# A change to a kernel

A Trainium2 kernel in Tile. Each change is traced through the code before it is run; then its result is given, and at the end why.

## The inputs

From the reference program:

~~~python
kernel_name = 'mk_gnn_resnorm_d4_gnn_r8_b444d9'
~~~

The reference program's inputs, by name, type and shape:

~~~text
x: float32 [12500, 128]
src: int32 [200000]
dst: int32 [200000]
edge_attr_32: float32 [200000, 32]
edge_attr_32_n2: float32 [200000, 32]
edge_attr_50: float32 [200000, 50]
edge_type_16: int32 [200000]
edge_weight: float32 [200000]
L0_gnn_fw1: float32 [50, 128]
L0_gnn_fb1: float32 [128]
L0_gnn_fw2: float32 [128, 128]
L0_gnn_fb2: float32 [128]
L0_gnn_aw1: float32 [128, 128]
L0_gnn_ab1: float32 [128]
L0_gnn_aw2: float32 [128, 128]
L0_gnn_ab2: float32 [128]
L0_gnn_ow1: float32 [128, 128]
L0_gnn_ob1: float32 [128]
L0_gnn_ow2: float32 [128, 128]
L0_gnn_ob2: float32 [128]
L2_gnn_W1: float32 [128, 128]
L2_gnn_b1: float32 [128]
L2_gnn_W2: float32 [128, 128]
L2_gnn_b2: float32 [128]
L3_gnn_weight: float32 [8, 128, 128]
L3_gnn_comp: float32 [16, 8]
L3_gnn_attn_w1: float32 [320, 128]
L3_gnn_attn_b1: float32 [128]
L3_gnn_attn_w2: float32 [128, 1]
L3_gnn_attn_b2: float32 [1]
L3_gnn_update: float32 [128, 128]
~~~

## The kernel

This version passes the check below. Parts that the changes do not touch are left out, as marked.

~~~python
from contextlib import ExitStack
import concourse.bass as bass
import concourse.tile as tile
from concourse import mybir
from concourse.masks import make_identity
from concourse._compat import with_exitstack
F32 = mybir.dt.float32
BF16 = mybir.dt.bfloat16
I32 = mybir.dt.int32
AF = mybir.ActivationFunctionType
OP = mybir.AluOpType
AX = mybir.AxisListType
PSUM = bass.MemoryType.PSUM
DRAM = bass.MemoryType.DRAM
P = 128
N = 12500
D = 128
E = 200000
NB = 98
NP = NB * P
NW = NP + P
GE = 512
J = GE // P
NG = -(-E // GE)
EP = NG * GE
T = NG * J
NDF = 50
AHEAD = 3
HALF = 24
K = 4
ZF = 18
AC = 64
RL = 8
# ... lines 34 to 40 stand in the diff
NBASIS = 8
DE = 32
class Consts:
    def __init__(self, nc, pool):
        self.ident = pool.tile([P, P], F32, name="ident")
        make_identity(nc, self.ident)
        self.row = pool.tile([P, P], F32, name="row")
        nc.gpsimd.iota(self.row, pattern=[[1, P]], base=0, channel_multiplier=0,
                       allow_small_or_imprecise_dtypes=True)
        self.nodes = pool.tile([P, NB + 1], F32, name="nodes")
        nc.gpsimd.iota(self.nodes, pattern=[[P, NB + 1]], base=0, channel_multiplier=1,
                       allow_small_or_imprecise_dtypes=True)
        self.ones = pool.tile([P, P], F32, name="ones")
        nc.vector.memset(self.ones, 1.0)
        self.one_b = pool.tile([P, 1], BF16, name="one_b")
        nc.vector.memset(self.one_b, 1.0)
        self.eps = pool.tile([P, 1], F32, name="eps")
        nc.vector.memset(self.eps, EPS)
        self.zero = pool.tile([P, 1], F32, name="zero_c")
        nc.vector.memset(self.zero, 0.0)
        self.before = pool.tile([P, P], BF16, name="before")
        nc.vector.tensor_scalar(self.before, self.row, self.nodes[:, 0:1], None, op0=OP.is_lt)
def bcast(ap, n, parts=P):
    return bass.AP(tensor=ap.tensor, offset=ap.offset, ap=[[0, parts], [1, n]])
def column(ap, n):
    return bass.AP(tensor=ap.tensor, offset=ap.offset, ap=[[1, n], [1, 1]])
def blocks(ap):
    return ap.rearrange("(b p) d -> p b d", p=P)
def by_partition(ap):
    return ap[:NP].rearrange("(p b) d -> p b d", p=P)
def groups_of(n, step):
    return [(a, min(step, n - a)) for a in range(0, n, step)]
def load_const(nc, pool, ap, shape, name, queue=None):
    t = pool.tile(shape, F32, name=name)
    (queue or nc.sync).dma_start(t, ap)
    return t
def most_node(g):
    return N * ((g + AHEAD) * GE / E) ** 2
def last_group_of(b):
    g = 0
    while most_node(g + 1) < P * b - 0.5:
        g += 1
    return g
def least_group_of(b):
    return min(NG - 1, -(-int(E * (P * b / N) ** 0.5) // GE) + AHEAD)
def dense_plan():
    def degree(e):
        return E * E / (2 * N * max(e, 1))
    def columns(c):
        for k in (4, 2, 1, 0):
            inner, edges = (HW - 1) * degree((c + max(k, 1)) * P), k * P or P // 2
# ... lines 92 to 95 left out
    for _ in range(HBATCHES):
        first, units = c * P, []
        while (k := columns(c)) is not None:
            e = c * P + (0 if k else P // 2)
            if N * (e * e - first * first) / E ** 2 + 4.5 * (e - first) ** 0.5 / degree(e) + 1 > HS - HW:
# ... lines 101 to 115 left out
HK = HB * HS // P
HBLOCKS = int(N * (HC * P / E) ** 2 - 20) // P
class Edges:
    def __init__(self, tc, c, i, pool):
        self.nc, self.c, self.i = tc.nc, c, i
        self.at = pool.tile([P, T], I32, name="at")
        self.drel = pool.tile([P, T], F32, name="drel")
        self.base = pool.tile([1, NG], I32, name="base")
        self.fits = pool.tile([1, 1], I32, name="fits")
        self.dense_at = pool.tile([P, HC], F32, name="dense_at")
        self.dense_key = pool.tile([P, HC], F32, name="dense_key")
        self.dense_lo = pool.tile([P, HC], F32, name="dense_lo")
        self.dense_w = pool.tile([P, HC], F32, name="dense_w")
        self.dense_base = pool.tile([1, UNITS], I32, name="dense_base")
        self.dense_off = pool.tile([1, UNITS], I32, name="dense_off")
    def load_more(self, pool, queue):
        self.w = pool.tile([P, T], F32, name="wgt")
        queue.dma_start(self.w, self.i["w_c"])
        self.rel = pool.tile([P, T], I32, name="rel")
        queue.dma_start(self.rel, self.i["rel_c"])
    def steps(self, wk, ps):
        nc, c, i = self.nc, self.c, self.i
        def one(tag):
            return wk.tile([P, 1], F32, name=tag, tag=tag)
        def by_group(tag):
            return ps.tile([P, NG], F32, name=tag, tag=tag)
        src = wk.tile([P, T], I32, name="src_in")
        dst = wk.tile([P, T], I32, name="dst_in")
        over = wk.tile([P, T], F32, name="over")
        fits_f = wk.tile([1, 1], F32, name="fits_f")
        nc.sync.dma_start(dst, i["dst_c"])
        nc.sync.dma_start(self.base, i["dst_r"][:, 0:1].rearrange("g o -> o g"))
        flat = i["dst_r"].rearrange("g e -> (g e)")
        for k, a, n, u, m in KINDS:
            of = flat[a * P:(a + n) * P].rearrange("(u e) -> u e", u=m)[:, 0:1]
            nc.sync.dma_start(self.dense_base[:, u:u + m], of.rearrange("u o -> o u"))
        nc.sync.dma_start(src, i["src_c"])
        nc.sync.dma_start(self.dense_w, i["w_c"][:, :HC])
        late = wk.tile([1, NG], F32, name="late")
        nc.gpsimd.iota(late, pattern=[[1, NG]], base=AHEAD, channel_multiplier=0,
                       allow_small_or_imprecise_dtypes=True)
        yield
        base = wk.tile([1, NG], F32, name="base_f")
        nc.vector.tensor_copy(base, self.base)
        pb = by_group("pb")
        nc.tensor.matmul(pb, c.ones[0:1, :], base, start=True, stop=True)
        step = wk.tile([1, NG], F32, name="step")
        nc.vector.memset(step, float(P))
        nc.vector.tensor_tensor(step[:, :NG - 1], base[:, 1:], base[:, :NG - 1], op=OP.subtract)
        px = by_group("px")
        nc.tensor.matmul(px, c.ones[0:1, :], step, start=True, stop=True)
        yield
        first = wk.tile([1, UNITS], F32, name="first_f")
        nc.vector.tensor_copy(first, self.dense_base)
        of_half = wk.tile([1, HC, 2], F32, name="of_half")
        of_batch = wk.tile([1, UNITS], F32, name="of_batch")
        for k, a, n, u, m in KINDS:
            nc.vector.tensor_copy(of_half[:, a:a + n, :].rearrange("o c h -> o (c h)").rearrange("o (u k) -> o u k", u=m),
                                  first[:, u:u + m, None].to_broadcast([1, m, 2 * n // m]))
        half = wk.tile([1, 2, P], F32, name="half")
        nc.vector.memset(half, 0.0)
        for h in range(2):
            nc.vector.memset(half[:, h, h * (P // 2):(h + 1) * (P // 2)], 1.0)
        pu = by_group("pu")[:, :HC]
        for h in range(2):
            nc.tensor.matmul(pu, half[:, h, :], of_half[:, :, h], start=h == 0, stop=h == 1)
        yield
        for batch in DENSE:
            a = UNIT[batch[0][0]]
            n = sum(1 if k else 2 for _, k in batch)
            nc.vector.tensor_copy(of_batch[:, a:a + n], first[:, a:a + 1].to_broadcast([1, n]))
        nc.vector.tensor_tensor(of_batch, first, of_batch, op=OP.subtract)
        nc.vector.tensor_copy(self.dense_off, of_batch)
        far, near = wk.tile([1, 1], F32, name="far"), wk.tile([1, 1], F32, name="near")
        nc.vector.tensor_reduce(far, of_batch, axis=AX.X, op=OP.max)
        nc.vector.tensor_reduce(near, of_batch, axis=AX.X, op=OP.min)
        nc.vector.tensor_scalar(far, far, float(HS - HW), None, op0=OP.is_le)
        nc.vector.scalar_tensor_tensor(far, near, 0.0, far, op0=OP.is_ge, op1=OP.mult)
        yield
        nc.vector.tensor_tensor(self.drel.rearrange("p (g j) -> p g j", j=J),
                                dst.rearrange("p (g j) -> p g j", j=J),
                                pb[:, :, None].to_broadcast([P, NG, J]), op=OP.subtract)
        yield
        most, least, good = one("most"), one("least"), one("good")
        nc.vector.tensor_reduce(most, self.drel, axis=AX.X, op=OP.max)
        yield
        whole, rest = E // P, E % P
        nc.vector.tensor_reduce(least, self.drel[:, :whole], axis=AX.X, op=OP.min)
# ... lines 204 to 207 left out
        nc.vector.tensor_tensor(over.rearrange("p (g j) -> p g j", j=J),
                                self.drel.rearrange("p (g j) -> p g j", j=J),
                                px[:, :, None].to_broadcast([P, NG, J]), op=OP.subtract)
# ... lines 211 to 221 left out
        pg = by_group("pb")
        nc.tensor.matmul(pg[0:1, 0:1], good, c.ones[:, 0:1], start=True, stop=True)
# ... lines 224 to 231 left out
        nc.vector.scalar_tensor_tensor(self.at, src, float(NB), hi, op0=OP.mult, op1=OP.add)
# ... lines 233 to 235 left out
        nc.vector.scalar_tensor_tensor(late, late, N * (GE / E) ** 2, base, op0=OP.mult, op1=OP.is_ge)
# ... lines 237 to 239 left out
        nc.vector.scalar_tensor_tensor(few, base[:, gs:gs + 1], P * HALF - 0.5, few, op0=OP.is_ge, op1=OP.mult)
        nc.vector.scalar_tensor_tensor(few, base[:, GH:GH + 1], P * HBLOCKS - 0.5, few, op0=OP.is_ge, op1=OP.mult)
# ... lines 242 to 244 left out
def gather(nc, pool, table, idx, name="xg"):
# ... lines 246 to 251 left out
def one_hot(nc, c, pool, at, dtype, width=P, name="oh"):
    oh = pool.tile([P, J, width], dtype, name=name)
# ... lines 254 to 265 left out
class Sums:
    def __init__(self, nc, pool, tag, one_bank=False):
        self.nc, self.pool, self.tag, self.n, self.one_bank = nc, pool, tag, 0, one_bank
        self.bank = pool.tile([P, 4, P], F32, name="pa", tag=tag, bufs=1) if one_bank else None
    def of(self, x, oh):
        if self.n % 4 == 0 and not self.one_bank:
            self.bank = self.pool.tile([P, 4, P], F32, name="pa", tag=self.tag)
        pa = self.bank[:, self.n % 4, :]
        self.n += 1
        for j in range(J):
            self.nc.tensor.matmul(pa, x[:, j, :], oh[:, j, :], start=j == 0, stop=j == J - 1)
        return pa
class Bases:
    def __init__(self, engine, row, name, most=NP - 1):
        self.engine, self.row, self.name, self.most, self.of, self.n = engine, row, name, most, {}, 0
# ... lines 281 to 290 left out
def add_window(nc, acc, pa, bases, g, width=P):
    to = acc[:, bass.ds(bases[g], width)]
    nc.vector.tensor_add(to, to, pa)
# ... lines 294 to 304 left out
    nc.vector.tensor_tensor(to, off, at, op=OP.add)
# ... lines 306 to 312 left out
def fill_zero(zero, acc, queue, part=None):
    flat = acc.rearrange("(p r) d -> p (r d)", p=P)
    step = NW // ZF
    for k in range(ZF) if part is None else (part,):
        queue.dma_start(flat[:, k * step:(k + 1) * step], zero)
# ... lines 318 to 346 left out
def kernel_body(ctx: ExitStack, tc: tile.TileContext, i, out):
    nc = tc.nc
    consts = ctx.enter_context(tc.tile_pool(name="consts", bufs=1))
    dram = ctx.enter_context(tc.tile_pool(name="dram", bufs=1, space=DRAM))
# ... lines 351 to 359 left out
    counts, weights = (dram.tile([HBATCHES * P, NB * HS], F32, name=f"dense_{n}") for n in ("counts", "weights"))
# ... lines 361 to 390 left out
    xp = ctx.enter_context(tc.tile_pool(name="xp", bufs=1))
# ... lines 392 to 462 left out
    with tc.manual_schedule(), tc.tile_pool(name="n0", bufs=3) as wk, tc.tile_pool(name="prep", bufs=1) as fp, \
            tc.tile_pool(name="prep_ps", bufs=1, space=PSUM) as eps, tc.tile_pool(name="n0p", bufs=2, space=PSUM) as ps:
# ... lines 465 to 467 left out
    def finish_steps(last_step, first, apart, lowest=0, apart_from=0, ready=0):
        at, free, early = {}, first, list(range(apart_from))
        for b in reversed(range(apart_from, NB)):
            last = NG - 1 - max(lowest, last_group_of(b)) + last_step
            while early and max(free, ready) + apart <= last:
                free = at[early.pop()] = max(free, ready)
                free += apart
            free = at[b] = max(free, last)
            free += apart
        for b in reversed(early):
            at[b] = free = max(free, ready)
            free += apart
        return at
    class Blocks:
        def __init__(self, starts):
            self.todo = {}
            self.starts = starts
        def stage(self, after, f):
            for b, s in self.starts.items():
                self.todo.setdefault(s + after, []).append((f, b))
        def run(self, s):
            for f, b in self.todo.pop(s, ()):
                f(b)
        @property
        def end(self):
            return max(self.todo, default=-1)
    def moments(pool, xb):
        st = pool.tile([P, 6], F32, name="st", tag="st")
        nc.vector.bn_stats(st, xb)
        mv = pool.tile([P, 2], F32, name="mv", tag="mv")
        nc.vector.bn_aggr(mv, st)
        return mv
    def root(pool, mv):
        rs = pool.tile([P, 1], F32, name="rs", tag="rs")
        nc.scalar.activation(rs, mv[:, 1:2], AF.Sqrt, bias=c.eps)
        return rs
    def normed(pool, xb, mv, rs):
        nc.vector.reciprocal(rs, rs)
        off = pool.tile([P, 1], F32, name="off1", tag="off1")
        nc.vector.scalar_tensor_tensor(off, mv[:, 0:1], -1.0, rs, op0=OP.mult, op1=OP.mult)
# ... lines 508 to 522 stand in the diff
        return table.rearrange("(b p) f -> p b f", p=P)[:, r * HB:(r + 1) * HB, h * HS:(h + n) * HS]
    def layers_0_and_1(wk, small, dn, ps):
        low_groups = least_group_of(HALF)
        low_blocks = -(-int(most_node(low_groups - 1) + P + 1) // P)
        dense = dn.tile([P, NB, HS], F32, name="dense", tag="dense", bufs=1)
        nc.vector.memset(dense, 0.0)
        zero = acc[:, :NW // ZF]
        nc.sync.dma_start(upper[NP:], zero[:, :D])
        fill = [(a, k) for a in sums for k in range(ZF)]
        fixed = ps.tile([P, 4, P], F32, name="fixed", tag="fixed", bufs=1)
        before = fixed[:, 3, :]
        nc.vector.tensor_copy(before, c.before)
        group_sums = Sums(nc, ps, "pa", one_bank=True)
        first_bases = Bases(nc.vector, ed.base, "first")
        def big(tag, bufs=3, dtype=F32, shape=None):
            return wk.tile(shape or [P, J, P], dtype, name=tag, tag=tag, bufs=bufs)
# ... lines 539 to 551 stand in the diff
        def b_add(b):
            xb = x[:, b, :]
            nc.vector.scalar_tensor_tensor(xb, xb, 2.0, fixed[:, 1, :], op0=OP.mult, op1=OP.add)
            nc.vector.tensor_add(xb, xb, w.ob2)
            bst[b]["mv"] = moments(small, xb)
        def b_root(b):
            bst[b]["rs"] = root(small, bst[b]["mv"])
        def b_norm(b):
            normed(small, x[:, b, :], bst[b].pop("mv"), bst[b].pop("rs"))
        def b_store(b):
            if b >= HALF:
                nc.sync.dma_start(row_block(upper, b), x[:, b, :])
            if b < low_blocks:
                nc.sync.dma_start(row_block(lower, b), x[:, b, :])
        for after, f in ((11, b_store), (8, b_norm), (7, b_root), (6, b_add), (4, b_out), (3, b_silu),
                         (1, b_hidden), (0, b_copy)):
            blk.stage(after, f)
        deg_row = acc[0:1, :]
        win_bases = Bases(nc.sync, ed.base, "second")
        deg_bases = Bases(nc.vector, ed.base, "degree")
        comp = small.tile([NBASIS, NREL], F32, name="comp", tag="comp", bufs=1)
        nc.scalar.dma_start(comp, i["L3_gnn_compT"])
# ... lines 574 to 580 stand in the diff
            nc.sync.dma_start(t[:, :n], i["src_c"][:, q * SC:q * SC + n])
            f = small.tile([P, SC], F32, name="src_f", tag="src_f", bufs=2)
            nc.scalar.copy(f[:, :n], t[:, :n])
            srcs[q] = f
        L1 = NG + 1
        dts, hs, xgs, ms, ohs, phs, pws, pas = ({} for _ in range(8))
        rows, wins, pairs, pasts, tos, pcs, cnts, pms, msgs, rel = ({} for _ in range(10))
        s = 0
        todo = DenseSteps(dn, ps, dense, fixed, L1 + 10, blk.end + 4)
        while s < L1 + NG - GH + 10 or s <= blk.end or s <= todo.end:
            def group(stage, start=0):
                g = NG - 1 - (s - start - stage)
                return g if (GH if start else 0) <= g < NG else None
            if (n := s - 6) in range(0, NB, 7):
                load_x(NB - 7 - n, 7)
            if (g := group(0)) is not None:
                dts[g] = big("dt")[:NDF].rearrange("p j e -> p (j e)")
                nc.sync.dma_start(dts[g], i["dfT"][:, g * GE:(g + 1) * GE])
                if s > 20 and fill:
                    a, k = fill.pop(0)
                    fill_zero(zero, a, nc.sync, k)
            if (g := group(3)) is not None:
                hs[g] = big("h").rearrange("p j e -> p (j e)")
                nc.scalar.activation(hs[g], phs.pop(g), AF.Silu, bias=w.fb1)
                xgs[g] = gather(nc, gp, tables[0], ed.at[:, cols(g)])
            if (g := group(5)) is not None:
                pw = pws[g] = ps.tile([P, J, D], F32, name="pw", tag="pw", bufs=3)
                nc.tensor.matmul(pw, w.ones3, w.fb2, start=True, stop=False)
                h = hs.pop(g)
                for j in range(J):
                    nc.tensor.matmul(pw[:, j, :], h[:, j * P:(j + 1) * P], w.fw2, start=False, stop=j == J - 1)
            if (g := group(8)) is not None:
                pas[g] = group_sums.of(ms.pop(g), ohs.pop(g))
            if (g := group(7)) is not None:
# ... lines 615 to 621 left out
            if (g := group(11)) is not None:
                add_window(nc, acc, pas.pop(g), first_bases, g)
# ... lines 624 to 632 left out
            if (g := group(2, L1)) is not None:
                if s <= NG + 6:
                    pair = dn.tile([P, 2, J, P], BF16, name="dense_hi", tag="dense_hi", bufs=4)
# ... lines 636 to 638 left out
                k = g * J % SC
                one_hots_on_act(pair, rows.pop(g), ed.drel[:, cols(g)], srcs[g * J // SC][:, k:k + J])
                pasts[g] = small.tile([P, J], F32, name="past", tag="past")
                nc.scalar.activation(pasts[g], ed.at[:, cols(g)], AF.Identity, bias=c.nodes[:, NB:NB + 1], scale=-1.0)
            if (g := group(0, L1)) is not None:
# ... lines 644 to 648 left out
                if g * J // SC not in srcs:
                    sources(g * J // SC)
# ... lines 651 to 665 left out
            if (g := group(7, L1)) is not None:
                msg = gp.tile([P, J, D], F32, name="xg", tag="xg")
                nc.scalar.copy(msg, pms.pop(g))
                msgs[g] = msg
            if (g := group(8, L1)) is not None:
                scatter_add(nc, sums, tos.pop(g), msgs.pop(g), (NG - 1 - g) * J)
            t = s - L1
            if t in relation_at:
                k = relation_at[t]
                rel[k] = wt = big("dt", shape=[NBASIS, 512])
                nc.scalar.dma_start(wt, bases_of[:, k * 512:(k + 1) * 512])
            if t - 2 in relation_at:
                k = relation_at[t - 2]
                wt = rel[k]
                rel[k] = pr = ps.tile([NREL, 512], F32, name="pw", tag="pw", bufs=3)
                nc.tensor.matmul(pr, comp, wt, start=True, stop=True)
            if t - 3 in relation_at:
                k = relation_at[t - 3]
                wr = big("h", shape=[NREL, 512])
                nc.scalar.copy(wr, rel.pop(k))
                nc.scalar.dma_start(wrel_d[:, k * 512:(k + 1) * 512], wr)
            todo.give(s, deg_row)
            blk.run(s)
            s += 1
        for a, k in fill:
            fill_zero(zero, a, nc.sync, k)
        nc.sync.dma_start(deg_d, deg_row)
    class DenseSteps:
        def __init__(self, dn, ps, dense, fixed, first_weights, first_products):
            self.dn, self.ps, self.dense, self.fixed = dn, ps, dense, fixed
            self.key = dn.tile([P, NB * HW], F32, name="dense_row", tag="dense_row", bufs=1)
            nc.gpsimd.iota(self.key, pattern=[[1, NB * HW]], base=0, channel_multiplier=0,
                           allow_small_or_imprecise_dtypes=True)
            self.offs = Bases(nc.vector, ed.dense_off, "dense_off", HS - HW)
            self.degs = Bases(nc.vector, ed.dense_base, "dense_deg")
            self.rows = Bases(nc.sync, ed.dense_base, "dense_win")
# ... lines 702 to 708 stand in the diff
                        n = 2 if k + 1 < len(units) and units[k][1] * units[k + 1][1] and \
                            units[k][1] + units[k + 1][1] <= 4 else 1
                        s = int(t)
                        for u in units[k:k + n]:
                            self.later(self.given, s, self.make, kind, u)
                            self.later(self.given, s + 1, self.multiply, kind, u)
                            self.later(self.taken, s + 2, self.add, kind, u)
                        k += n
                        t += rate
                    self.later(self.given, s + 3, self.store, kind, b)
                    self.later(self.taken, s + apart + 1, self.clear, 0)
                    self.later(self.taken, s + apart + 2, self.clear, 1)
                    t = s + 1 + apart
            for r in range(ROUNDS):
                start = first_products + r * (NB + 8)
                self.later(self.given, start - 3, self.load_rows, r)
                for k, h in enumerate(reversed(range(NB))):
                    if h % 2:
                        self.later(self.given, start + k, self.load, r, h - 1)
                    self.later(self.taken, start + k + 3, self.line_up, h)
                    self.later(self.given, start + k + 3, self.turn, h)
                    self.later(self.taken, start + k + 4, self.copy, h)
                    self.later(self.given, start + k + 5, self.product, h)
                    self.later(self.taken, start + k + 6, self.add_rows, h)
            self.end = max(max(self.taken), max(self.given))
        def later(self, when, s, f, *args):
            when.setdefault(s, []).append((f, args))
        def take(self, s):
            for f, args in self.taken.pop(s, ()):
                f(*args)
        def give(self, s, deg_row):
            self.deg_row = deg_row
            for f, args in sorted(self.given.pop(s, ()), key=lambda fa: fa[0] == self.make):
                f(*args)
        def tile(self, tag, n, dtype, bufs=4):
            t = self.dn.tile([P, n * (4 // mybir.dt.size(dtype))], dtype, name=tag, tag=tag, bufs=bufs)
            return t[:, :n]
        def make(self, kind, unit):
            c0, n = unit
            n = n or 1
            dtype = F32 if kind else BF16
            made = self.made[c0] = []
            for col in range(c0, c0 + n):
                lo = self.tile("dense_lo", P, dtype)
                hi = self.tile("dense_hi", J * P, dtype)[:, :NB * HW]
                if kind:
                    nc.vector.tensor_scalar(lo, c.row, ed.dense_lo[:, col:col + 1], None, op0=OP.is_equal)
                    nc.vector.tensor_scalar(hi, self.key, ed.dense_key[:, col:col + 1], ed.dense_w[:, col:col + 1],
                                            op0=OP.is_equal, op1=OP.mult)
                else:
                    for to, of, at in ((lo, c.row, ed.dense_lo), (hi, self.key, ed.dense_key)):
                        nc.scalar.activation(to, of, AF.Abs, bias=at[:, col:col + 1], scale=-1.0)
                        nc.scalar.activation(to, to, AF.Relu, bias=c.ones[:, 0:1], scale=-1.0)
                made.append((lo, hi))
            if kind:
                ones = self.ones[c0] = self.dn.tile([P, J, HW], BF16, name="dense_one", tag="dense_one", bufs=4)
                for j in range(n):
                    nc.vector.tensor_scalar(ones[:, j, :], c.row[:, :HW], ed.dense_at[:, c0 + j:c0 + j + 1], None,
                                            op0=OP.is_equal)
        def multiply(self, kind, unit):
            c0, n = unit
            made, ones, out = self.made.pop(c0), self.ones.pop(c0, None), self.sums.setdefault(c0, [])
            for part in (slice(0, P),) if n else (slice(0, P // 2), slice(P // 2, P)):
                pk = self.ps.tile([P, J * P], F32, name="du", tag="du", bufs=2)
                for j, (lo, hi) in enumerate(made):
                    nc.tensor.matmul(pk[:, :NB * HW], lo[part], hi[part], start=j == 0, stop=j == len(made) - 1)
                if kind:
                    for j in range(len(made)):
                        nc.tensor.matmul(pk[0:1, NB * HW:NB * HW + HW], c.one_b[part], ones[part, j, :],
                                         start=j == 0, stop=j == len(made) - 1)
                out.append(pk)
        def add(self, kind, unit):
            c0, n = unit
            for u, pk in enumerate(self.sums.pop(c0), UNIT[c0]):
                to = self.dense[:, :, bass.ds(self.offs[u], HW)]
                nc.vector.tensor_tensor(to, to, pk[:, :NB * HW].rearrange("p (h n) -> p h n", n=HW), op=OP.add)
                if kind:
                    add_window(nc, self.deg_row, pk[0:1, NB * HW:NB * HW + HW], self.degs, u, HW)
        def store(self, kind, b):
            nc.sync.dma_start((weights if kind else counts)[b * P:(b + 1) * P, :],
                              self.dense.rearrange("p h n -> p (h n)"))
        def clear(self, k):
            half = self.dense.rearrange("p h n -> p (h n)")[:, k * NB * HS // 2:(k + 1) * NB * HS // 2]
            nc.scalar.copy(half, c.zero.to_broadcast([P, NB * HS // 2]))
        def load_rows(self, r):
            self.nodes = self.dn.tile([P, HK, D], F32, name="dense_x", tag="dense_x", bufs=1)
            for b, units in enumerate(DENSE[r * HB:(r + 1) * HB]):
                k = b * HS % P
                nc.sync.dma_start(self.nodes[k:k + HS, b * HS // P, :],
                                  lower[bass.ds(self.rows[UNIT[units[0][0]]], HS), :])
        def load(self, r, h):
# ... lines 800 to 806 stand in the diff
        def turn(self, h):
            line = self.line.pop(h).rearrange("p b n -> p (b n)")
            pt = self.turned[h] = self.ps.tile([P, HK, P], F32, name="pa", tag="pa", bufs=1)
            for k in range(HK):
                nc.tensor.transpose(pt[:, k, :], line[:, k * P:(k + 1) * P], c.ident)
        def copy(self, h):
            self.at[h] = self.dn.tile([P, HK, P], F32, name="dense_t", tag="dense_t")
            nc.scalar.copy(self.at[h], self.turned.pop(h))
        def product(self, h):
            at = self.at.pop(h)
            po = self.out[h] = self.fixed[:, h % 2, :]
            for k in range(HK):
                nc.tensor.matmul(po, at[:, k, :], self.nodes[:, k, :], start=k == 0, stop=k == HK - 1)
        def add_rows(self, h):
            nc.vector.tensor_add(x[:, h, :], x[:, h, :], self.out.pop(h))
    def one_hots_on_act(pair, row, at, src):
        for j in range(J):
            nc.scalar.activation(pair[:, 0, j, :], c.row, AF.Abs, bias=at[:, j:j + 1], scale=-1.0)
        for j in range(J):
            nc.scalar.activation(pair[:, 1, j, :], row[:, j, :], AF.Abs, bias=src[:, j:j + 1], scale=-1.0)
        flat = pair.rearrange("p a j e -> p (a j e)")
        nc.scalar.activation(flat, flat, AF.Relu, bias=c.ones[:, 0:1], scale=-1.0)
    def twins_by_group(small, ahead, eq, before, past, at):
        nc.vector.tensor_tensor(ahead, eq, before[:, None, :].to_broadcast([P, J, P]), op=OP.mult)
        n = small.tile([P, J], F32, name="n_ahead", tag="n_ahead")
        nc.vector.tensor_reduce(n, ahead, axis=AX.X, op=OP.add)
        nc.vector.scalar_tensor_tensor(n, n, 0.0, past, op0=OP.is_gt, op1=OP.mult)
        to = small.tile([P, J], I32, name="to", tag="to", bufs=9)
        nc.vector.tensor_tensor(to, n, at, op=OP.add)
        return to
    def nodes_1(wk, small, ps):
        parts = groups_of(NB - 4, 4) + [(NB - 4, 2), (NB - 2, 1), (NB - 1, 1)]
        clear = groups_of(NW, -(-NW // len(parts)))
        loaded, mvs, rss = {}, {}, {}
        def load(q):
# ... lines 842 to 848 left out
        for s in range(len(parts) + 3):
# ... lines 850 to 879 left out
            for a, n in clear[s:s + 1]:
                nc.scalar.activation(acc[0:1, a:a + n], acc[0:1, a:a + n], AF.Identity, scale=0.0)
    def layers_2_and_3(wk, kp, small, ps):
        def const(ap, shape, name):
            return load_const(nc, kp, ap, shape, name, nc.scalar)
        ed.load_more(kp, nc.scalar)
# ... lines 886 to 888 left out
        wrel = kp.tile([P, NREL, D], F32, name="wrel")
# ... lines 890 to 893 left out
        def part(tag, bufs=1):
# ... lines 895 to 898 left out
        blk = Blocks(finish_steps(7, 0, 3, GH, HBLOCKS, ROUNDS * (NB + HB) + 2))
        bst = {b: {} for b in range(NB)}
        into = rel_table.rearrange("(p b r) d -> b p r d", r=NREL, p=P)
        def b_turn(b):
            t = bst[b]
# ... lines 904 to 906 left out
        def b_turned(b):
            t = bst[b]
            t["xt"] = part("xt")
            nc.scalar.copy(t["xt"], nodes[:, 0, :])
        def b_parts(b):
            t = bst[b]
# ... lines 913 to 915 left out
        def b_out(b):
            t = bst[b]
            nc.tensor.matmul(nodes[:, 1, :], t.pop("a"), w1, start=True, stop=False)
            nc.tensor.matmul(nodes[:, 1, :], t.pop("m"), w2, start=False, stop=True)
        def b_leak(b):
            t = bst[b]
# ... lines 922 to 926 left out
        def b_root(b):
            bst[b]["rs"] = root(small, bst[b]["mv"])
        def b_norm(b):
            normed(small, x[:, b, :], bst[b].pop("mv"), bst[b].pop("rs"))
        def b_again(b):
            nc.tensor.transpose(nodes[:, 2, :], x[:, b, :], c.ident)
            nc.sync.dma_start(row_block(table3, b), x[:, b, :])
            bst[b]["deg"] = part("deg", 2)
            nc.sync.dma_start(bst[b]["deg"], deg_d[:, b * P:(b + 1) * P].to_broadcast([P, P]))
        def b_turned_again(b):
            t = bst[b]
            t["x3"] = part("x3")
            nc.scalar.copy(t["x3"], nodes[:, 2, :])
        def b_relations(b, r):
            t = bst[b]
# ... lines 942 to 946 left out
        def b_rows(b, r):
            t = bst[b]
# ... lines 949 to 954 left out
        for after, f in ((12, lambda b: b_rows(b, 8)), (11, lambda b: b_rows(b, 0)),
                         (11, lambda b: b_relations(b, 8)), (10, lambda b: b_relations(b, 0)),
                         (9, b_turned_again), (8, b_again), (7, b_norm), (6, b_root), (5, b_leak), (3, b_out),
                         (2, b_parts), (1, b_turned), (0, b_turn)):
            blk.stage(after, f)
        third, group_sums = Bases(nc.vector, ed.base, "third"), Sums(nc, ps, "pa")
        rows_done = T
        def relation_rows(until):
            nonlocal rows_done
# ... lines 964 to 966 left out
        dense_sums = [ps.tile([P, HB, HS], F32, name=f"dense_sums{r}", tag=f"dense_sums{r}", bufs=1)
# ... lines 968 to 971 left out
        def load_dense(queue=nc.sync):
# ... lines 973 to 975 left out
            t = wk.tile([P, HB, 2, HS], F32, name="dense_w_in", tag="dense_w_in", bufs=3)
# ... lines 977 to 979 left out
        def dense_step(s):
# ... lines 981 to 987 left out
            elif 0 <= (b := s - len(turns) - 2) < HBATCHES:
                add_window(nc, acc, dense_sums[b // HB][:, b % HB, :], dense_rows, UNIT[DENSE[b][0][0]], HS)
        ohs, xgs, pas = {}, {}, {}
        s = 0
        while s < NG - GH + 7 or s <= blk.end:
# ... lines 993 to 995 left out
            if (g := group(0)) is not None:
                xgs[g] = gather(nc, gp, tables[2], ed.at[:, cols(g)])
                ohs[g] = one_hot_weighted(nc, c, buffer("oh", 5), ed.drel[:, cols(g)], ed.w[:, cols(g)])
            if (g := group(2)) is not None:
                pas[g] = group_sums.of(xgs.pop(g), ohs.pop(g))
            if (g := group(6)) is not None:
                add_window(nc, acc, pas.pop(g), third, g)
# ... lines 1003 to 1010 left out
        alpha = kp.tile([P, NREL], F32, name="alpha")
        attention_of_relations(kp, small, nodes, alpha)
# ... lines 1013 to 1032 left out
        for after, f in ((6, c_store), (5, c_norm), (4, c_root), (3, c_add), (1, c_turn), (0, c_copy)):
            blk.stage(after, f)
        fourth, group_sums = Bases(nc.vector, ed.base, "fourth"), Sums(nc, ps, "pa")
        att_done = T
        def attention(until):
            nonlocal att_done
# ... lines 1039 to 1047 left out
        while s < NG + 7 or s <= blk.end:
# ... lines 1049 to 1051 left out
            if (g := group(0)) is not None:
                xgs[g] = gather(nc, gp, rel_table, ed.at[:, cols(g)])
# ... lines 1054 to 1057 left out
            if (g := group(2)) is not None:
                pas[g] = group_sums.of(xgs.pop(g), ohs.pop(g))
            if (g := group(6)) is not None:
                add_window(nc, acc, pas.pop(g), fourth, g)
            blk.run(s)
            s += 1
    def attention_of_relations(kp, small, pn, alpha):
# ... lines 1065 to 1072 left out
        wa = load_const(nc, kp, aw1[0:D, :], [D, D], "wa", nc.scalar)
        wb = load_const(nc, kp, aw1[D:2 * D, :], [D, D], "wb", nc.scalar)
        wc = load_const(nc, kp, aw1[2 * D:, :], [2 * DE, D], "wc", nc.scalar)
        ba = load_const(nc, kp, column(i["L3_gnn_attn_b1"], D), [P, 1], "ba", nc.scalar)
        wv = load_const(nc, kp, i["L3_gnn_attn_w2"], [D, 1], "wv", nc.scalar)
        bv = load_const(nc, kp, bcast(i["L3_gnn_attn_b2"], 1, NREL), [NREL, 1], "bv", nc.scalar)
# ... lines 1079 to 1097 left out
    def filters(ps, wk, dt, h_name="h"):
# ... lines 1099 to 1109 left out
    def filtered(ps, wk, h, xg):
        pw = filter_rows(ps, h)
        m = wk.tile([P, J, D], F32, name="m")
        nc.vector.tensor_mul(m, pw, xg)
        return m
    def any_order(message, keys, key, accs, rows=None):
        with tc.tile_pool(name="gl", bufs=2) as ld, tc.tile_pool(name="gw", bufs=2) as wk, \
                tc.tile_pool(name="gps", bufs=1, space=PSUM) as ps, tc.For_i(0, NG, 1) as it:
# ... lines 1118 to 1134 left out
        at = wk.tile([P, J], I32, name=f"at_{name}")
        nc.vector.tensor_copy(at, idx[:, bass.ds(it * J, J)])
        return gather(nc, wk, table, at, name)
    def weighted(it, wk, xg, weight):
# ... lines 1139 to 1141 left out
        nc.vector.tensor_tensor(m, xg, ww[:, :, None].to_broadcast([P, J, D]), op=OP.mult)
        return m
    def collect(accs):
        with tc.tile_pool(name="kl", bufs=2) as ld, tc.tile_pool(name="kps", bufs=2, space=PSUM) as ps:
# ... lines 1146 to 1163 left out
    def layer0_any():
        with tc.tile_pool(name="gz", bufs=1) as zp:
# ... lines 1166 to 1169 left out
        def message(it, ld, wk, ps):
            dt = ld.tile([NDF, GE], F32, name="dt")
            nc.sync.dma_start(dt, i["dfT"][:, bass.ds(it * GE, GE)])
            return filtered(ps, wk, filters(ps, wk, dt), rows_of(it, wk, tables[0], ed.at, "xg"))
        with tc.tile_pool(name="dk", bufs=1) as kp:
            any_order(message, i["dst_r"], load_dst(kp), general[0])
        collect(general[0])
    def layer1_any():
        with tc.tile_pool(name="dk", bufs=1) as kp:
            dst = load_dst(kp)
            def message(it, ld, wk, ps):
                return rows_of(it, wk, tables[1], dst, "xg")
            src = kp.tile([P, T], I32, name="src")
            nc.sync.dma_start(src, i["src_c"])
            any_order(message, i["src_r"], src, sums, ed.at)
        with tc.tile_pool(name="wr", bufs=2) as wk, tc.tile_pool(name="wrp", bufs=2, space=PSUM) as ps:
# ... lines 1186 to 1188 left out
    def layer2_any():
        def message(it, ld, wk, ps):
            return weighted(it, wk, rows_of(it, wk, tables[2], ed.at, "xg"), ed.w)
        with tc.tile_pool(name="dk", bufs=1) as kp:
            any_order(message, i["dst_r"], load_dst(kp), general[1])
        collect(general[1])
        with tc.tile_pool(name="qw", bufs=1) as wk, tc.tile_pool(name="qh", bufs=3) as hot, tc.tile_pool(name="qps", bufs=1, space=PSUM) as ps:
# ... lines 1196 to 1203 left out
            pd = ps.tile([P, NB], F32, name="pd")
# ... lines 1205 to 1211 left out
    def layer3_any(row_of, alpha):
        def message(it, ld, wk, ps):
            return weighted(it, wk, rows_of(it, wk, rel_table, row_of, "xg"), weight)
        with tc.tile_pool(name="dk", bufs=1) as kp:
            weight = kp.tile([P, T], F32, name="att")
            for a in range(0, T, AC):
                t = attention_any(kp, alpha, a)
                n = min(AC, T - a)
                nc.vector.tensor_copy(weight[:, a:a + n], t[:, :n])
            any_order(message, i["dst_r"], load_dst(kp), general[2])
        collect(general[2])
    def nodes0():
        with tc.tile_pool(name="m0", bufs=3) as wk, tc.tile_pool(name="m0s", bufs=1) as sp, \
                tc.tile_pool(name="m0p", bufs=2, space=PSUM) as ps:
# ... lines 1226 to 1234 left out
    def nodes1():
        with tc.tile_pool(name="m1", bufs=3) as wk, tc.tile_pool(name="m1s", bufs=1) as sp:
# ... lines 1237 to 1248 left out
    def nodes2(alpha):
        with tc.tile_pool(name="m2", bufs=2) as wk, tc.tile_pool(name="m2s", bufs=1) as sp, \
                tc.tile_pool(name="m2p", bufs=1, space=PSUM) as ps:
# ... lines 1252 to 1334 left out
            pb = ps.tile([P, NREL], F32, name="pv")
            nc.tensor.matmul(pb, al.to_broadcast([NREL, P]), c.ident[:NREL, :NREL], start=True, stop=True)
            nc.vector.tensor_copy(alpha, pb)
# ... lines 1338 to 1347 left out
    def nodes3():
        with tc.tile_pool(name="m3s", bufs=1) as sp, tc.tile_pool(name="m3p", bufs=3, space=PSUM) as ps:
            norm = Norm(tc, c, x, sp, "norm3")
            for b0, n in groups_of(NB, 4):
                pt = ps.tile([P, 4, D], F32, name="pt")
                for b in range(n):
                    nc.tensor.transpose(pt[:, b, :], acc_of(b0, n)[:, b, :], c.ident)
                xs = x[:, b0:b0 + n, :]
                nc.vector.scalar_tensor_tensor(xs, pt[:, :n], 0.0, xs, op0=OP.max, op1=OP.add)
                norm.blocks(b0, n)
                whole = min(n, N // P - b0)
                nc.sync.dma_start(blocks(out[b0 * P:(b0 + whole) * P, :]), x[:, b0:b0 + whole, :])
                if whole < n:
                    nc.sync.dma_start(out[N // P * P:N, :], x[:N % P, N // P, :])
    def any_edges():
        with tc.tile_pool(name="gf", bufs=1) as fp:
            ed.load_more(fp, nc.sync)
            w.deg = fp.tile([P, NB], F32, name="deg")
            for b0, n in groups_of(NB, 14):
                load_x(b0, n)
            any_layers()
    def any_layers():
        layer0_any()
        nodes0()
        nc.vector.memset(acc, 0.0)
        layer1_any()
        nodes1()
        layer2_any()
        with tc.tile_pool(name="at", bufs=1) as ap:
            alpha = ap.tile([P, NREL], F32, name="alpha")
            row_of = ap.tile([P, T], I32, name="row_of")
            nc.vector.scalar_tensor_tensor(row_of, ed.at, float(NREL), ed.rel, op0=OP.mult, op1=OP.add)
            nodes2(alpha)
            layer3_any(row_of, alpha)
# ... lines 1382 to 1389 stand in the diff
          "L0_gnn_fw1", "L0_gnn_fb1", "L0_gnn_fw2", "L0_gnn_fb2", "L0_gnn_aw1", "L0_gnn_ab1", "L0_gnn_aw2",
          "L0_gnn_ab2", "L0_gnn_ow1", "L0_gnn_ob1", "L0_gnn_ow2", "L0_gnn_ob2", "L2_gnn_b1",
          "L2_gnn_b2", "L3_gnn_weight", "L3_gnn_attn_w1", "L3_gnn_attn_b1",
          "L3_gnn_attn_w2", "L3_gnn_attn_b2", "L3_gnn_update"]
_TURNED = ["L2_gnn_W1", "L2_gnn_W2", "L3_gnn_comp"]
def laid_out(inputs):
    import numpy as np
    def padded(a, n, fill):
        return np.concatenate([a, np.full((n - a.shape[0],) + a.shape[1:], fill, a.dtype)])
    def columns(a):
        return a.reshape(NG, J, P).transpose(2, 0, 1).reshape(P, T)
    a = {n: np.asarray(v) for n, v in inputs.items()}
    out = {n: a[n] for n in _AS_IS}
    out |= {n + "T": a[n].T for n in _TURNED}
    x = padded(a["x"], NP, 0)
    out["x"] = x.reshape(NB, P, D).transpose(1, 0, 2).reshape(P, NB * D)
    out["xT"] = x.T
    out["dfT"] = padded(a["edge_attr_50"], EP, 0).T
    src = padded(a["src"], EP, NP - 1)
    out["src_c"], out["src_r"] = columns(src), src.reshape(NG, GE)
    out["dst_c"] = columns(padded(a["dst"], EP, -1))
    out["dst_r"] = padded(a["dst"], EP, NP - 1).reshape(NG, GE)
    out["rel_c"] = columns(padded(a["edge_type_16"], EP, 0))
    out["w_c"] = columns(padded(a["edge_weight"], EP, 0))
    return {n: np.ascontiguousarray(v) for n, v in out.items()}
def kernel(**inputs):
    import concourse.bacc as bacc
    from concourse.bass_utils import run_bass_kernel_spmd
    nc = bacc.Bacc("TRN2", target_bir_lowering=False, num_devices=1)
    arrays, args = {}, {}
    for name, a in laid_out(inputs).items():
        arrays[f"in_{name}"] = a
        args[name] = nc.dram_tensor(f"in_{name}", a.shape, mybir.dt.from_np(a.dtype),
                                    kind="ExternalInput").ap()
    out = nc.dram_tensor("out", (N, D), F32, kind="ExternalOutput").ap()
# ... lines 1425 to 1428 left out
~~~

## The check

Each version is built for the chip and then run in the instruction-level simulator with its race detector on. The run must end, and the outputs must be finite and agree with the reference within bounds. A version can fail by a data race, a semaphore race, a deadlock, NaN or inf, wrong values, a read of memory that it has not written, or a refusal by the build. The simulator fills memory that was never written with NaN and refuses most reads of bytes that still belong to an earlier tile. Tile gives a tile its slot at its first write; tiles of one tag take their slots in the order in which the code first writes them, while other ready work may be reordered; a deadlock over slots is found when the kernel is built.

## Change 1, to the kernel above

~~~diff
--- before.py
+++ after.py
@@ -34,7 +34,7 @@
 EPS = 1e-5
 HW = 5
 HS = 32
-HB = 12
+HB = 16
 ROUNDS = 2
 HBATCHES = HB * ROUNDS
 NREL = 16
@@ -508,15 +508,17 @@
         nc.scalar.activation(xb, xb, AF.Identity, bias=off, scale=rs)
     def row_block(table, b):
         return table[b * P:(b + 1) * P, :]
+    gp = None
     def windows():
+        nonlocal gp
         with tc.manual_schedule():
-            with tc.tile_pool(name="pa", bufs=3) as wk, tc.tile_pool(name="pas", bufs=4) as small, \
+            with tc.tile_pool(name="xg", bufs=6) as gp, tc.tile_pool(name="pa", bufs=3) as wk, tc.tile_pool(name="pas", bufs=4) as small, \
                     tc.tile_pool(name="pd", bufs=2) as dn, tc.tile_pool(name="pps", bufs=2, space=PSUM) as ps:
                 layers_0_and_1(wk, small, dn, ps)
             with tc.tile_pool(name="pn", bufs=4) as wk, tc.tile_pool(name="pns", bufs=4) as small, \
                     tc.tile_pool(name="pnps", bufs=3, space=PSUM) as ps:
                 nodes_1(wk, small, ps)
-            with tc.tile_pool(name="pb", bufs=2) as wk, tc.tile_pool(name="pbk", bufs=1) as kp, \
+            with tc.tile_pool(name="xg", bufs=7) as gp, tc.tile_pool(name="pb", bufs=2) as wk, tc.tile_pool(name="pbk", bufs=1) as kp, \
                     tc.tile_pool(name="pbs", bufs=4) as small, tc.tile_pool(name="pbps", bufs=2, space=PSUM) as ps:
                 layers_2_and_3(wk, kp, small, ps)
     def dense_part(table, r, h, n):
@@ -539,13 +541,13 @@
         blk = Blocks(finish_steps(12, 0, 3))
         bst = {b: {} for b in range(NB)}
         def b_copy(b):
-            t = bst[b]["a"] = small.tile([P, P], F32, name="a", tag="a", bufs=2)
+            t = bst[b]["a"] = small.tile([P, P], F32, name="a", tag="a", bufs=1)
             nc.vector.tensor_copy(t, acc[:, b * P:(b + 1) * P])
             nc.vector.memset(acc[:, b * P:(b + 1) * P], 0.0)
         def b_hidden(b):
             nc.tensor.matmul(fixed[:, 0, :], w.ow1, bst[b].pop("a"), start=True, stop=True)
         def b_silu(b):
-            h = bst[b]["h"] = small.tile([P, P], F32, name="hb", tag="hb", bufs=2)
+            h = bst[b]["h"] = small.tile([P, P], F32, name="hb", tag="hb", bufs=1)
             nc.scalar.activation(h, fixed[:, 0, :], AF.Silu, bias=w.ob1)
         def b_out(b):
             nc.tensor.matmul(fixed[:, 1, :], bst[b].pop("h"), w.ow2, start=True, stop=True)
@@ -574,7 +576,7 @@
         bases_of = i["L3_gnn_weight"].rearrange("b d o -> b (d o)")
         relation_at = {14 + 3 * k: k for k in range(D * D // 512)}
         srcs = {}
-        SC = 64
+        SC = 8
         def sources(q):
             n = min(SC, T - q * SC)
             t = small.tile([P, SC], I32, name="src_i", tag="src_i", bufs=2)
@@ -702,7 +704,7 @@
             self.taken, self.given = {}, {}
             self.made, self.sums, self.ones = {}, {}, {}
             self.chunk, self.line, self.turned, self.at, self.out = {}, {}, {}, {}, {}
-            for kind, t, apart, rate in ((0, 8.0, 4, 1.68), (1, first_weights, 3, 1.2)):
+            for kind, t, apart, rate in ((0, 8.0, 4, 1.18), (1, first_weights, 3, 0.9)):
                 for b, units in enumerate(DENSE):
                     k = 0
                     while k < len(units):
@@ -800,7 +802,7 @@
             self.chunk[h // 2] = self.dn.tile([P, HB, 2, HS], F32, name="dense_in", tag="dense_in")
             nc.sync.dma_start(self.chunk[h // 2].rearrange("p b h n -> p b (h n)"), dense_part(counts, r, h, 2))
         def line_up(self, h):
-            self.line[h] = self.dn.tile([P, HB, HS], F32, name="dense_line", tag="dense_line")
+            self.line[h] = self.dn.tile([P, HB, HS], F32, name="dense_line", tag="dense_line", bufs=1)
             nc.scalar.copy(self.line[h], self.chunk[h // 2][:, :, h % 2, :])
             if h % 2 == 0:
                 self.chunk.pop(h // 2)
@@ -1382,8 +1384,7 @@
         nodes3()
     fits = nc.values_load(ed.fits[0:1, 0:1], min_val=0, max_val=1)
     with tc.If(fits > 0) as arm:
-        with tc.tile_pool(name="xg", bufs=7) as gp:
-            windows()
+        windows()
     with arm.Else():
         any_edges()
 _AS_IS = ["edge_attr_32", "edge_attr_32_n2",
~~~

### Trace

1. Inventory, in diff order.
 - `HB = 16`: HBATCHES 24→32. HK = HB*HS/P goes 3→4. HC, UNITS, GH and HBLOCKS follow from the plan. The shapes of `dense_in`, `dense_line`, `dense_t`, `dense_x`, `dense_w_in`, `dense_sums`, the turn tile and the DRAM tables grow.
 - `gp` moves into `windows` as two pools named `xg`, with 6 and 7 slots.
 - Tags `a` and `hb` go to one slot.
 - `SC = 8`: `src_i` and `src_f` shrink and are reloaded more often.
 - Rates 1.68→1.18 (counts) and 1.2→0.9 (weights).
 - `dense_line` gets one slot.
 - The outer pool is removed.

2. PSUM. `pt` is [P, 4, P] F32 = 2048 bytes, exactly one bank and the size of the `pa` tile in `Sums` with `one_bank=True`. `dense_sums` is 16*32*4 = 2048 bytes, also one bank each. `pk` still uses 490+5 columns of 512. Bank counts do not change, and no matmul output exceeds 512 columns.

3. Does HC still fit `pu = by_group("pu")[:, :HC]`, where NG = ceil(200000/512) = 391? A batch admits units whose start is below about 26 nodes less a slack of 2.4 to 3.9. Node position is 3.125e-7*e². Estimated batches: 125 nodes at e=20000 take about 5, 405 nodes at e=36000 about 16, and the remaining 16 at about 22 nodes each give roughly 755. That is e≈49000 and HC≈384. Exceeding 391 needs about 783 nodes. Lines 92–95 of the plan are left out, so this is an estimate, with narrow room. HBLOCKS becomes (755-20)//128 = 5, and `base[:, GH:GH + 1]` near 755 clears 640-0.5.

4. Name `gp`. `gp = None` is bound in `tile_gnn_kernel`, `windows` declares `nonlocal gp`, and the `with` rebinds it before `layers_0_and_1` or `layers_2_and_3` is entered. Printed readers (`gather(nc, gp, ...)`, `gp.tile(...)`) are inside those two functions, and `any_edges` uses its own pools. `nodes_1` runs without it, as its printed lines allow.

5. Six `xg` slots. Group g is gathered at stage 3. The printed `ms.pop(g)` at stage 8 implies the product is made at stage 7 (lines 615–621 are left out). Tiles alive at a gather are those of the four previous steps plus the new one, five in all. Messages are written at stage 7 of the second half and scattered at stage 8. Six slots hold this.

6. `a` with one slot: `b_copy` at 0, `b_hidden` at 1, next block three steps later. `hb`: `b_silu` at 3 and `b_out` at 4. The reader precedes the next writer in program order. `dense_line`: `line_up(h)` and `turn(h)` share a step, and the next `line_up` is one step later. The ACT copy of h-1 waits only for the PE transposes of h.

7. `SC = 8`. T = 1564. g=390 gives q=195, n=min(8, 4)=4, k=0, slice 0:4. g=389 gives q=194, k=4. g=387 opens q=193 in the third slot turn. By then g=390 has passed `group(2, L1)`, which releases q=195. At g=0, q=0 and k=0. Two slots suffice, and every column read has been loaded.

8. Space in the first phase. Growth: `dense_in` 2048, `dense_t` 1024, `dense_x` 512, four [P, HC] columns about 800, two unit rows about 800; roughly 5.2 KB. Savings: `xg` 2048, `a` and `hb` 1024, `dense_line` 3072-2048 = 1024, sources about 900; roughly 5.0 KB. In the last phase `dense_w_in` adds 3072. The totals cannot be formed from the printed lines.

9. Rate 1.18. About 220 makes or merged pairs and 32 batches starting at 8: 220*1.18 plus about 3.3 a batch ends near step 373, before `first_weights` = 402 and before `pair` takes `dense_hi` at about step 394. Two makes never share a step, because 1.18 > 1. Counts are read from `first_products` on, after the last counts store.

10. Rate 0.9. `s = int(t)` with t=402.0 then 402.9 puts the first two weight units in step 402. Units (0,4) and (4,4) do not merge, since 8 > 4. That writes eight `dense_lo` and eight `dense_hi` tiles on four slots before either `multiply` in step 403. Is this a cycle? VectorE stops at the fifth `lo` until one of `self.make`'s first four is consumed. Those are read by `nc.tensor.matmul(pk[:, :NB * HW], lo[part], hi[part], ...)` on TensorE, which has its own instruction stream, as the Trainium skill's architecture overview states. Those matmuls need only the first make, already issued ahead on VectorE, and a free `du` slot. In `give(403)` multiplies sort ahead of makes, and blocks run after them, so `b_hidden` is behind and does not stand in the way. The printed TensorE work earlier in step 403 takes results of earlier steps. The wait is therefore resolved by another engine; it closes unless manual scheduling insists on a single global order, which no printed line shows.

11. Late units with n=0 make two `pk` tiles each, so two in one step want four `du` slots of two. TensorE stops at the third until `add(u0)` in the next step's take. Weight adds are registered before `add_rows`, so VectorE reaches that add without needing the stopped multiply. The place where `take` is called is left out. `ones` uses four slots, at most four alive.

12. `dense` between batches, with last make at s: last add s+2, store s+3, clears s+4 and s+5, next make s+4 and first add s+6. With 0.9 these remain in code order, and tracked dependencies order the accesses.

13. Weighing. No certain fault appears. The riskiest access is the second make of step 402 on reused `dense_lo` slots; it is released by the TensorE matmuls of step 403, which depend on nothing behind it. Remaining risks are a slot deadlock found at build if order is global, then unseen space totals and the HC margin. A pass is forecast, with moderate confidence.

Verdict before the run: it passes the check (chance of passing: 62 in 100).

### Result

The version deadlocked.

~~~text
DeadlockException: Deadlock detected!
Tile dense_lo_21410 (needed by I-21412, InstTensorScalarPtr from kernel.py::757) is waiting for a slot of tag 'dense_lo' (without tag= or offset=, a tile's tag is its name) of pool 'pd' (bufs=4); all of that tag's slots are held by dense_lo_21389, dense_lo_21393, dense_lo_21397, dense_lo_21401.
Tile dt_21647 (needed by I-21648, InstDMACopy from kernel.py::647) is waiting for a slot of tag 'dt' (without tag= or offset=, a tile's tag is its name) of pool 'pa' (bufs=3); all of that tag's slots are held by dt_21357, dt_21456, dt_21561.
Tile oh_21549 (needed by I-21550, InstActivation from kernel.py::826) is waiting for a slot of tag 'oh' (without tag= or offset=, a tile's tag is its name) of pool 'pa' (bufs=3); all of that tag's slots are held by oh_21287, oh_21345, oh_21444.
If the tiles on a line above must be live at the same time, raise bufs= for their tag or give some of them another tag.
  line 1426, in kernel: with tile.TileContext(nc) as tc:
~~~

## Trying a fix

Step 10 saw this pile-up but judged that it would clear. The first line of the message names `dense_lo_21410`, written by the VectorE compare of the weights branch of `make`. Its four slots are held by 21389, 21393, 21397 and 21401. These are four apart, one `lo` and one `hi` with a write each. A `dense_one` tile and its four writes end at 21409, so 21410 opens a second make directly after the first. Rate 0.9 causes this: `int(402.0)` and `int(402.9)` are both 402, while `multiply` comes in step 403. VectorE stops there. The `oh` and `dt` lines show ScalarE and a load stopped too; TensorE likely waits, through left-out lines, for later VectorE work before those products. The repair must keep makes in separate steps. A rate of 1.0 does so without the space of four more slots; the counts' 1.18 already does.

~~~diff
--- before.py
+++ after.py
@@ -705,5 +705,5 @@
             self.made, self.sums, self.ones = {}, {}, {}
             self.chunk, self.line, self.turned, self.at, self.out = {}, {}, {}, {}, {}
-            for kind, t, apart, rate in ((0, 8.0, 4, 1.18), (1, first_weights, 3, 0.9)):
+            for kind, t, apart, rate in ((0, 8.0, 4, 1.18), (1, first_weights, 3, 1.0)):
                 for b, units in enumerate(DENSE):
                     k = 0
~~~

With rate 1.0 each weights step makes at most four `lo` tiles, and the sort puts the previous step's `multiply` before the new make. Rate 1.2 already gave runs of five consecutive steps, so the slot pattern of `du` and `dense_one` is a known one; only the runs grow longer. No tile grows. The weights end later, which `todo.end` covers. The column count HC and left-out stages remain the risk, so a pass is likely but not certain. Chance of passing: 77 in 100.

The patched version passed the check.

The run confirms that whole steps clear the deadlock; the patched version was not run on a chip. TensorE's wait was a guess at left-out lines and stays unproven. "The repair must keep makes in separate steps" is too strict: a merged pair shares a step with at most four columns. The patch cures the fault for the check and gives up the 0.9 spacing. More `dense_lo` and `dense_hi` slots are another place, at a cost in space.

## Why change 1 failed

The deciding rule comes from the message: a tile waits until a slot of its tag is released. A release counts only if its reader can run without any work that the stopped write itself holds up. Before the change, 1.2 protected these lines: successive values of `t` lay more than one apart, so each step made one unit or one merged pair, at most four columns in all.

On a chip. The build stops while the instructions are being ordered, so no program exists and nothing reaches a chip.

The trace in hindsight. Step 10 found the place but closed the suspicion with "The printed TensorE work earlier in step 403 takes results of earlier steps" and treated those results as available. Results of step 402 that VectorE writes after the stopped make are not available, nor is VectorE work of step 403. The product `ahead` of `twins_by_group` is a likely one; its call is left out. Step 13 repeats the claim in "which depend on nothing behind it". Sorting multiplies ahead of makes helps only inside one `give`; it cannot lift the step-403 multiply over TensorE work written before `todo.give(s, deg_row)`.

The printed schedule already showed the warning: one four-column unit fills the slots, and its release was placed a step later than the next unit's writes. Step 9 applied nearly the right test, "Two makes never share a step", to the counts; step 10 did not carry it over to the weights. Taken literally the test is false, since the code puts both makes of a merged pair in one step; what holds is that a step then makes at most four columns.

Step 11 leaned on the same reasoning for `du`: VectorE was taken to reach `add` without a check of whether VectorE work written before it needs TensorE work behind the stopped multiply. No run shows that point alone; in the patched version two units with n=0 no longer share a step.

To carry over. When a software-pipeline rate drops below one step, list the integer steps that receive two producers and count their tiles against `bufs`. If the releasing consumer is written a step later, follow each engine's code order from the stopped write before calling the wait harmless.
